# A change to a kernel

A Trainium2 kernel in Tile for eight cores. Each change is traced through the code before it is run; then its result is given, and at the end why.

## The inputs

From the reference program:

~~~python
kernel_name = 'mk_seq_preln_d2_jaxref_r8_2c1e12'
~~~

The reference program's inputs, by name, type and shape, before any split over the cores:

~~~text
L0_attn_x: bfloat16 [8, 1024, 128]
L0_attn_q_w: bfloat16 [128, 128]
L0_attn_k_w: bfloat16 [128, 128]
L0_attn_v_w: bfloat16 [128, 128]
L0_attn_o_w: bfloat16 [128, 128]
L0_attn_cs_w1: bfloat16 [32, 128]
L0_attn_cs_b1: bfloat16 [32]
L0_attn_cs_w2: bfloat16 [16, 32]
L0_attn_cs_b2: bfloat16 [16]
L0_attn_decay_params: bfloat16 [16, 8]
L0_ffn_Wg: bfloat16 [8, 128]
L0_ffn_W1: bfloat16 [8, 352, 128]
L0_ffn_W2: bfloat16 [8, 128, 352]
L0_ffn_W3: bfloat16 [8, 352, 128]
L1_attn_Win: bfloat16 [128, 128]
L1_attn_b_in: bfloat16 [128]
L1_attn_Wg: bfloat16 [128, 128]
L1_attn_bg: bfloat16 [128]
L1_attn_Wout: bfloat16 [128, 128]
L1_attn_bout: bfloat16 [128]
L1_attn_convw: bfloat16 [128, 3]
L1_attn_convb: bfloat16 [128]
L1_attn_A: bfloat16 [128, 16]
L1_attn_Wb: bfloat16 [128, 16]
L1_attn_bb: bfloat16 [16]
L1_attn_Wc: bfloat16 [128, 16]
L1_attn_bc: bfloat16 [16]
L1_attn_Wdt: bfloat16 [128, 128]
L1_attn_bdt: bfloat16 [128]
L1_ffn_gate_w: bfloat16 [8, 128]
L1_ffn_gate_bias: bfloat16 [8]
L1_ffn_w1: bfloat16 [8, 128, 128]
L1_ffn_w3: bfloat16 [8, 128, 128]
L1_ffn_w2: bfloat16 [8, 128, 128]
L1_ffn_sw1: bfloat16 [256, 128]
L1_ffn_sw3: bfloat16 [256, 128]
L1_ffn_sw2: bfloat16 [128, 256]
~~~

## The kernel

This version passes the check below.

~~~python
import numpy as np
from concourse import mybir
BF = mybir.dt.bfloat16
F32 = mybir.dt.float32
I32 = mybir.dt.int32
OP = mybir.AluOpType
AF = mybir.ActivationFunctionType
AX = mybir.AxisListType
P = 128
T = 1024
NE = 8
HID = 352
HOFF = (0, 128, 224)
EPS = 1e-5
def input_shard_spec():
    return {"L0_attn_x": (("core_a", "core_b", "hbm"), None, None)}
def kernel(tc, ins, outs):
    from contextlib import ExitStack
    with ExitStack() as es:
        _Kernel(tc, ins, outs, es).run()
class _Kernel:
    def __init__(self, tc, ins, outs, es):
        self.tc, self.nc, self.ins, self.out = tc, tc.nc, ins, outs[0]
        self.es = es
        ent = es.enter_context
        self.cp = ent(tc.sbuf_pool(name="consts", bufs=1))
        self.wp = ent(tc.sbuf_pool(name="work", bufs=2))
        self.pp = ent(tc.psum_pool(name="pp", bufs=2))
        self.dp = ent(tc.tile_pool(name="dram", bufs=2, space=mybir_space_dram()))
    def ct(self, shape, dt, name):
        return self.cp.tile(list(shape), dt, name=name)
    def _ps(self, tag, bufs):
        return self.pp.tile([P, 512], F32, name=tag, tag=tag, bufs=bufs)
    def A(self):
        return self._ps("ha", 2)
    def B(self):
        return self._ps("hb", 2)
    def C(self):
        return self._ps("hc", 1)
    def LC(self):
        return self._ps("lc", 1)
    def X(self, which="px"):
        return self._ps(which, 1)
    def mm(self, out, lhsT, rhs, start=True, stop=True):
        return self.nc.tensor.matmul(out, lhsT, rhs, start=start, stop=stop)
    def load(self):
        nc, ins = self.nc, self.ins
        ident = np.eye(P, dtype=np.float32)
        cent = ident - 1.0 / P
        ones = np.full((P, P), 1.0 / P, dtype=np.float32)
        import ml_dtypes
        cst = nc.inline_tensor(np.concatenate([ident, cent, ones], 1).astype(ml_dtypes.bfloat16), name="cst")
        tieb = nc.inline_tensor(np.tile(np.arange(7, -1, -1, dtype=np.int32), (P, 4)), name="tieb")
        x = ins["L0_attn_x"][:, :, :].rearrange("b t d -> (b t) d")
        self.xT = self.ct([P, T], BF, "xT")
        self.cst = self.ct([P, 3 * P], BF, "cstt")
        self.I = self.cst[:, 0:P]
        self.CM = self.cst[:, P : 2 * P]
        self.ONE = self.cst[:, 2 * P : 2 * P + 1]
        nat = {}
        self.nat = nat
        q = nc.sync
        def natload(key, shape):
            t = self.ct(shape, BF, "n_" + key)
            q.dma_start(out=t[:], in_=ins[key][:, :])
            nat[key] = t
        def vec(key, n=P):
            return ins[key][:].rearrange("(p o) -> p o", o=1)
        self.cola = self.ct([P, 4], BF, "cola")
        self.colb = self.ct([P, 32], BF, "colb")
        nc.vector.memset(self.cola[:], 0.0)
        nc.vector.memset(self.colb[:], 0.0)
        q.dma_start_transpose(out=self.xT[:, 0:512], in_=x[0:512, :])
        q.dma_start(out=self.cst[:], in_=cst[:, :])
        natload("L0_attn_k_w", [P, P])
        natload("L0_attn_q_w", [P, P])
        natload("L0_attn_cs_w1", [32, P])
        natload("L0_attn_cs_w2", [16, 32])
        q.dma_start(out=self.cola[:, 0:1], in_=ins["L0_attn_decay_params"][:, :].rearrange("h (e o) -> (h e) o", o=1))
        q.dma_start(out=self.cola[0:32, 1:2], in_=vec("L0_attn_cs_b1"))
        self.b2t = self.ct([16, 1], BF, "b2t")
        q.dma_start(out=self.b2t[:], in_=vec("L0_attn_cs_b2"))
        natload("L0_attn_v_w", [P, P])
        natload("L0_attn_o_w", [P, P])
        natload("L0_ffn_Wg", [8, P])
        natload("L1_ffn_gate_w", [8, P])
        self.tieb = self.ct([P, 32], I32, "tieb")
        q.dma_start(out=self.tieb[:], in_=tieb[:, :])
        q.dma_start_transpose(out=self.xT[:, 512:1024], in_=x[512:1024, :])
        def tload(key, shape, src, name=None):
            t = self.ct(shape, BF, "t_" + (name or key))
            q.dma_start_transpose(out=t[:], in_=src)
            return t
        self.W1 = tload("L0_ffn_W1", [P, NE * HID], ins["L0_ffn_W1"][:, :, :].rearrange("e h d -> (e h) d"))
        self.W3 = tload("L0_ffn_W3", [P, NE * HID], ins["L0_ffn_W3"][:, :, :].rearrange("e h d -> (e h) d"))
        w2 = ins["L0_ffn_W2"][:, :, :].rearrange("e d h -> (e d) h")
        self.W2 = self.ct([P, 3, NE * P], BF, "W2")
        q.dma_start_transpose(out=self.W2[:, 0:2, :], in_=w2[:, 0:256])
        q.dma_start_transpose(out=self.W2[:, 2, :], in_=w2[:, 224:352])
        cb = self.colb
        for c, key in ((2, "L1_attn_b_in"), (3, "L1_attn_bg"), (4, "L1_attn_bout"), (5, "L1_attn_convb"), (6, "L1_attn_bdt")):
            q.dma_start(out=cb[:, c : c + 1], in_=vec(key))
        q.dma_start(out=cb[:, 7:10], in_=ins["L1_attn_convw"][:, :])
        q.dma_start(out=cb[:, 10:26], in_=ins["L1_attn_A"][:, :])
        q.dma_start(out=cb[0:16, 26:27], in_=vec("L1_attn_bb"))
        q.dma_start(out=cb[16:32, 26:27], in_=vec("L1_attn_bc"))
        for k in ("Win", "Wg", "Wout", "Wdt"):
            natload("L1_attn_" + k, [P, P])
        self.wbc = self.ct([P, 32], BF, "wbc")
        q.dma_start(out=self.wbc[:, 0:16], in_=ins["L1_attn_Wb"][:, :])
        q.dma_start(out=self.wbc[:, 16:32], in_=ins["L1_attn_Wc"][:, :])
        gb = ins["L1_ffn_gate_bias"][:].rearrange("(a e) -> a e", a=1)
        self.gbb = self.ct([P, 8], BF, "gbb")
        q.dma_start(out=self.gbb[:], in_=gb.to_broadcast([P, 8]))
        flat = lambda k: ins[k][:, :, :].rearrange("e a b -> (e a) b")
        self.V1 = self.ct([P, NE + 2, P], BF, "V1")
        self.V3 = self.ct([P, NE + 2, P], BF, "V3")
        self.V2 = self.ct([P, NE + 2, P], BF, "V2")
        f2 = lambda ap: ap.rearrange("p e d -> p (e d)")
        q.dma_start_transpose(out=f2(self.V1[:, 0:8, :]), in_=flat("L1_ffn_w1"))
        q.dma_start_transpose(out=f2(self.V3[:, 0:8, :]), in_=flat("L1_ffn_w3"))
        q.dma_start_transpose(out=f2(self.V2[:, 0:8, :]), in_=flat("L1_ffn_w2"))
        q.dma_start_transpose(out=f2(self.V1[:, 8:10, :]), in_=ins["L1_ffn_sw1"][:, :])
        q.dma_start_transpose(out=f2(self.V3[:, 8:10, :]), in_=ins["L1_ffn_sw3"][:, :])
        q.dma_start_transpose(out=self.V2[:, 8:10, :], in_=ins["L1_ffn_sw2"][:, :])
    def prep1(self):
        nc, nat = self.nc, self.nat
        act = nc.scalar.activation
        warm = self.ct([P, 1], F32, "warm")
        nc.vector.memset(warm[:], 0.0)
        act(out=warm[:], in_=warm[:], func=AF.Silu)
        self.mhalf = self.ct([P, 8], F32, "mhalf")
        nc.vector.memset(self.mhalf[:], -0.5)
        self.ca = self.ct([P, 4], F32, "ca")
        nc.vector.tensor_copy(self.ca[:], self.cola[:])
        I = self.I
        ps = self.B()
        for i, k in enumerate(("q", "k")):
            self.mm(ps[:, i * P : (i + 1) * P], nat[f"L0_attn_{k}_w"][:], I)
        self.mm(ps[:, 256:288], nat["L0_attn_cs_w1"][:], I[0:32, 0:32])
        self.mm(ps[:, 288:296], nat["L0_ffn_Wg"][:], I[0:8, 0:8])
        self.mm(ps[:, 296:304], nat["L1_ffn_gate_w"][:], I[0:8, 0:8])
        self.qk = self.ct([P, 304], BF, "qk")
        nc.vector.tensor_copy(self.qk[:], ps[:, 0:304])
        self.qT, self.kT, self.csT = self.qk[:, 0:P], self.qk[:, P : 2 * P], self.qk[:, 256:288]
        self.WgT, self.gwT = self.qk[:, 288:296], self.qk[:, 296:304]
        E16 = I[0:16, 0:16].rearrange("k (h o) -> k h o", o=1).to_broadcast([16, 16, 8])
        e16 = self.ct([16, P], BF, "e16")
        nc.vector.tensor_copy(e16[:].rearrange("k (h e) -> k h e", e=8), E16)
        ps = self.B()
        self.mm(ps[0:32, 0:128], nat["L0_attn_cs_w2"][:], e16[:])
        self.mm(ps[:, 128:129], e16[:], self.b2t[:])
        self.cs2 = self.ct([32, P], BF, "cs2")
        nc.vector.tensor_copy(self.cs2[:], ps[0:32, 0:128])
        self.hb2 = self.ct([P, 1], F32, "hb2")
        nc.vector.tensor_scalar(out=self.hb2[:], in0=ps[:, 128:129], scalar1=0.5, scalar2=None, op0=OP.mult)
        self.base = self.ct([P, 3], F32, "base")
        act(out=self.base[:, 0:1], in_=self.ca[:, 0:1], func=AF.Tanh, scale=0.5)
        nc.vector.tensor_scalar(out=self.base[:, 1:2], in0=self.base[:, 0:1], scalar1=0.05, scalar2=0.05, op0=OP.mult, op1=OP.add)
        nc.vector.tensor_scalar(out=self.base[:, 2:3], in0=self.base[:, 0:1], scalar1=0.55, scalar2=0.55, op0=OP.mult, op1=OP.add)
        Rrep = I.rearrange("k (h f o) -> k f h o", f=8, o=1).to_broadcast([P, 8, 16, 8])
        self.vrepw = self.ct([P, 8, P], BF, "vrepw")
        for g in range(2):
            pv = self.A()
            self.mm(pv[:].rearrange("p (f h e) -> p f h e", f=4, e=8), nat["L0_attn_v_w"][:], Rrep[:, 4 * g : 4 * g + 4])
            nc.scalar.copy(out=self.vrepw[:, 4 * g : 4 * g + 4, :].rearrange("p f m -> p (f m)"), in_=pv[:])
        self.owr = self.ct([P, 8, 16, 8], BF, "owr")
        ow = nat["L0_attn_o_w"][:].rearrange("d (h f o) -> d f h o", f=8, o=1).to_broadcast([P, 8, 16, 8])
        nc.vector.tensor_copy(self.owr[:], ow)
        self.orepw = self.ct([P, 8, P], BF, "orepw")
        for g in range(2):
            pv = self.A()
            for f in range(4):
                self.mm(pv[:, f * P : (f + 1) * P], self.owr[:, 4 * g + f].rearrange("d h e -> d (h e)"), I)
            nc.scalar.copy(out=self.orepw[:, 4 * g : 4 * g + 4, :].rearrange("p f m -> p (f m)"), in_=pv[:])
    def prep2(self):
        self.x1 = self.ct([P, T], BF, "x1")
        self.x2 = self.ct([P, T], BF, "x2")
        self.xp = self.ct([P, T + 2], BF, "xp")
        self.z = self.ct([P, T], BF, "z")
        self.gst = self.ct([P, 8], F32, "gst")
        self.hst = self.ct([P, 16], F32, "hst")
    def prep3(self):
        nc, I = self.nc, self.I
        nc.vector.memset(self.W2[0:32, 2, :], 0.0)
    def prep4(self):
        nc, I = self.nc, self.I
        self.cf = self.ct([P, 32], F32, "cf")
        nc.gpsimd.tensor_copy(self.cf[:], self.colb[:])
        self.convd = self.ct([P, 3, P], BF, "convd")
        for k in range(3):
            nc.gpsimd.tensor_scalar(out=self.convd[:, k, :], in0=I, scalar1=self.cf[:, 7 + k : 8 + k], scalar2=None, op0=OP.mult)
        self.gbf = self.ct([P, 2, 8], F32, "gbf")
        nc.gpsimd.tensor_copy(self.gbf[:], self.gbb[:].rearrange("p (o e) -> p o e", o=1).to_broadcast([P, 2, 8]))
        nc.gpsimd.memset(self.xp[:, 0:1], 0.0)
        nc.gpsimd.memset(self.xp[:, T + 1 : T + 2], 0.0)
    def ln(self, x, n, tag, px="px", bufs=2):
        nc, wp = self.nc, self.wp
        J = n // P
        W = 512 if tag == "1" else 256
        pc = self.X(px)
        self.mm(pc[:, 0:n], self.CM, x)
        xc = wp.tile([P, W], BF, name="xc" + tag)
        sq = wp.tile([P, W], BF, name="sq" + tag)
        nc.scalar.copy(out=xc[:, 0:n], in_=pc[:, 0:n])
        nc.scalar.activation(out=sq[:, 0:n], in_=pc[:, 0:n], func=AF.Square)
        pv = self.X(px)
        for j in range(J):
            self.mm(pv[:, j : j + 1], sq[:, j * P : (j + 1) * P], self.ONE)
        v = wp.tile([P, 4], F32, name="lnv" + tag)
        nc.vector.tensor_scalar(out=v[:, 0:J], in0=pv[:, 0:J], scalar1=EPS, scalar2=None, op0=OP.add)
        r = wp.tile([P, 4], BF, name="lnr" + tag)
        nc.gpsimd.tensor_tensor(out=r[:, 0:J], in0=v[:, 0:J], in1=self.mhalf[:, 0:J], op=OP.pow)
        pr = self.X(px)
        for j in range(J):
            self.mm(pr[:, j * P : (j + 1) * P], r[:, j : j + 1].to_broadcast([P, P]), self.I)
        xn = wp.tile([P, W], BF, name="xn" + tag, tag="xn" + tag, bufs=bufs)
        nc.vector.tensor_tensor(out=xn[:, 0:n], in0=xc[:, 0:n], in1=pr[:, 0:n], op=OP.mult)
        return xn
    def pre1(self, c):
        nc, wp = self.nc, self.wp
        act = nc.scalar.activation
        n, t0 = 512, 512 * c
        xn = self.ln(self.xT[:, t0 : t0 + n], n, "1")
        pl = self.X()
        self.mm(pl[0:32, 0:n], self.csT, xn[:])
        pk = self.X("py")
        self.mm(pk[:, 0:n], self.kT, xn[:])
        u = wp.tile([32, n], BF, name="u1")
        act(out=u[:], in_=pl[0:32, 0:n], func=AF.Tanh, bias=self.ca[0:32, 1:2])
        k = wp.tile([P, n], BF, name="k1")
        nc.scalar.copy(out=k[:], in_=pk[:, 0:n])
        pl = self.X()
        self.mm(pl[:, 0:n], self.cs2[:], u[:])
        lam = wp.tile([P, n], F32, name="lam")
        act(out=lam[:], in_=pl[:, 0:n], func=AF.Tanh, scale=0.5, bias=self.hb2[:])
        pq = self.X("py")
        self.mm(pq[:, 0:n], self.qT, xn[:])
        q = wp.tile([P, n], BF, name="q1")
        nc.scalar.copy(out=q[:], in_=pq[:, 0:n])
        nc.vector.tensor_scalar(out=lam[:], in0=lam[:], scalar1=self.base[:, 1:2], scalar2=self.base[:, 2:3], op0=OP.mult, op1=OP.add)
        nc.vector.tensor_scalar(out=lam[:], in0=lam[:], scalar1=0.0, scalar2=0.9995, op0=OP.max, op1=OP.min)
        return [[t[:, 256 * h : 256 * h + 256] for t in (xn, k, q, lam)] for h in range(2)]
    def s1(self, c, xn, k, q, lam):
        nc, wp = self.nc, self.wp
        n, t0 = 256, 256 * c
        po = self.LC()
        b2 = lambda ap: ap.rearrange("p (o t) -> p o t", o=1).to_broadcast([P, 2, n])
        for g in range(4):
            pv = self.A()
            for i in range(2):
                self.mm(pv[:, i * n : (i + 1) * n], self.vrepw[:, 2 * g + i, :], xn)
            vr = wp.tile([P, 2, n], BF, name="vr", bufs=3)
            nc.scalar.copy(out=vr[:].rearrange("p f t -> p (f t)"), in_=pv[:])
            nc.gpsimd.tensor_tensor(out=vr[:], in0=vr[:], in1=b2(k), op=OP.mult)
            S = wp.tile([P, 2, n], BF, name="S", bufs=3)
            for i in range(2):
                f = 2 * g + i
                nc.vector.tensor_tensor_scan(S[:, i, :], lam, vr[:, i, :], 0.0 if c == 0 else self.gst[:, f : f + 1], OP.mult, OP.add)
            if c < 3:
                nc.vector.tensor_copy(self.gst[:, 2 * g : 2 * g + 2], S[:, :, n - 1])
            pr = wp.tile([P, 2, n], BF, name="qS", bufs=2)
            nc.vector.tensor_tensor(out=pr[:], in0=S[:], in1=b2(q), op=OP.mult)
            for i in range(2):
                f = 2 * g + i
                self.mm(po[:, 0:n], self.orepw[:, f, :], pr[:, i, :], start=f == 0, stop=f == 7)
        nc.vector.tensor_tensor(out=self.x1[:, t0 : t0 + n], in0=po[:, 0:n], in1=self.xT[:, t0 : t0 + n], op=OP.add)
    def route(self, xn, n, wT, bias, tag, px="py"):
        nc, wp = self.nc, self.wp
        J = n // P
        sh = [P, J, 8]
        def t(nm, dt=F32):
            return wp.tile([P, 2, 8], dt, name=nm)
        b8 = lambda ap: ap.rearrange("p (j o) -> p j o", o=1).to_broadcast(sh)
        pl = self.X(px)
        for j in range(J):
            self.mm(pl[:, j * 8 : j * 8 + 8], xn[:, j * P : (j + 1) * P], wT)
        plv = pl[:, 0 : J * 8].rearrange("p (j e) -> p j e", e=8)
        m = wp.tile([P, 2], F32, name="rm")
        nc.vector.tensor_reduce(out=m[:, 0:J], in_=plv, axis=AX.X, op=OP.max)
        d = t("rd")
        nc.vector.tensor_tensor(out=d[:, 0:J], in0=plv, in1=b8(m[:, 0:J]), op=OP.subtract)
        th = t("rth")
        nc.scalar.activation(out=th[:, 0:J], in_=d[:, 0:J], func=AF.Tanh, scale=0.5)
        den = t("rden")
        nc.vector.tensor_scalar(out=den[:, 0:J], in0=th[:, 0:J], scalar1=-1.0, scalar2=1.0, op0=OP.mult, op1=OP.add)
        nc.vector.reciprocal(out=den[:, 0:J], in_=den[:, 0:J])
        ex = t("rex")
        nc.vector.scalar_tensor_tensor(out=ex[:, 0:J], in0=th[:, 0:J], scalar=1.0, in1=den[:, 0:J], op0=OP.add, op1=OP.mult)
        Z = wp.tile([P, 2], F32, name="rZ")
        nc.vector.tensor_reduce(out=Z[:, 0:J], in_=ex[:, 0:J], axis=AX.X, op=OP.add)
        rz = wp.tile([P, 2], F32, name="rrz")
        if bias is not None:
            nc.vector.reciprocal(out=rz[:, 0:J], in_=Z[:, 0:J])
            nc.vector.tensor_tensor(out=ex[:, 0:J], in0=ex[:, 0:J], in1=b8(rz[:, 0:J]), op=OP.mult)
            V = t("rV")
            nc.vector.tensor_tensor(out=V[:, 0:J], in0=ex[:, 0:J], in1=bias[:, 0:J], op=OP.add)
        else:
            V = ex
        K = t("rK")
        tb = self.tieb[:, 0 : J * 8].rearrange("p (j e) -> p j e", e=8)
        nc.vector.scalar_tensor_tensor(
            out=K[:, 0:J].bitcast(I32), in0=V[:, 0:J].bitcast(I32), scalar=-8, in1=tb, op0=OP.bitwise_and, op1=OP.bitwise_or
        )
        t8 = t("rt8")
        for j in range(J):
            nc.vector.max(t8[:, j, :], K[:, j, :])
        mk = t("rmk")
        nc.vector.tensor_tensor(out=mk[:, 0:J], in0=K[:, 0:J], in1=t8[:, 0:J, 1:2].to_broadcast(sh), op=OP.is_ge)
        g = wp.tile([P, 2, 8], BF, name="rg")
        if bias is not None:
            nc.vector.tensor_tensor(out=g[:, 0:J], in0=ex[:, 0:J], in1=mk[:, 0:J], op=OP.mult)
        else:
            dn = wp.tile([P, 2], F32, name="rdn")
            nc.vector.tensor_tensor(out=dn[:, 0:J], in0=t8[:, 0:J, 0], in1=t8[:, 0:J, 1], op=OP.add)
            nc.vector.scalar_tensor_tensor(out=dn[:, 0:J], in0=Z[:, 0:J], scalar=1e-20, in1=dn[:, 0:J], op0=OP.mult, op1=OP.add)
            nc.vector.reciprocal(out=rz[:, 0:J], in_=dn[:, 0:J])
            nc.vector.tensor_tensor(out=mk[:, 0:J], in0=ex[:, 0:J], in1=mk[:, 0:J], op=OP.mult)
            nc.vector.tensor_tensor(out=g[:, 0:J], in0=mk[:, 0:J], in1=b8(rz[:, 0:J]), op=OP.mult)
        pt = self.X(px)
        for j in range(J):
            self.mm(pt[0:8, j * P : (j + 1) * P], g[:, j, :], self.I)
        gs = wp.tile([8, 256], BF, name="gs")
        nc.scalar.copy(out=gs[:, 0:n], in_=pt[0:8, 0:n])
        gd = self.dp.tile([8, 256], BF, name="gd")
        nc.sync.dma_start(out=gd[:, 0:n], in_=gs[:, 0:n])
        G = wp.tile([P, 8, 256], BF, name="G" + tag, tag="G" + tag, bufs=2)
        nc.sync.dma_start(out=G[:, :, 0:n], in_=gd[:, 0:n].rearrange("(o a) b -> o a b", o=1).to_broadcast([P, 8, n]))
        return G
    def pre2(self, c):
        xn = self.ln(self.x1[:, 256 * c : 256 * c + 256], 256, "2", "py", bufs=4)
        return xn, self.route(xn, 256, self.WgT, None, "2")
    def s2(self, c, xn, G):
        nc, wp = self.nc, self.wp
        act = nc.scalar.activation
        n, t0 = 256, 256 * c
        po = self.C()
        for e in range(NE):
            nc.gpsimd.tensor_tensor(out=G[:, e, :], in0=G[:, e, :], in1=xn[:], op=OP.mult)
        for r in range(12):
            ej = [divmod(2 * r + i, 3) for i in range(2)]
            w = lambda W, e, j: W[:, e * HID + HOFF[j] : e * HID + HOFF[j] + P]
            pa = self.A()
            for i, (e, j) in enumerate(ej):
                self.mm(pa[:, i * n : (i + 1) * n], w(self.W1, e, j), xn[:])
            s = wp.tile([P, 512], BF, name="sil2", bufs=3)
            act(out=s[:], in_=pa[:], func=AF.Silu)
            pb = self.B()
            for i, (e, j) in enumerate(ej):
                self.mm(pb[:, i * n : (i + 1) * n], w(self.W3, e, j), G[:, e, :])
            h = wp.tile([P, 512], BF, name="h2", bufs=3)
            nc.vector.tensor_tensor(out=h[:], in0=s[:], in1=pb[:], op=OP.mult)
            for i, (e, j) in enumerate(ej):
                self.mm(po[:, 0:n], self.W2[:, j, e * P : (e + 1) * P], h[:, i * n : (i + 1) * n], start=r + i == 0, stop=r == 11 and i == 1)
        nc.vector.tensor_tensor(out=self.x2[:, t0 : t0 + n], in0=po[:, 0:n], in1=self.x1[:, t0 : t0 + n], op=OP.add)
    def post2(self, c):
        nc, wp = self.nc, self.wp
        act = nc.scalar.activation
        n, t0 = 256, 256 * c
        xn3 = self.ln(self.x2[:, t0 : t0 + n], n, "3")
        pw = self.X()
        self.mm(pw[:, 0:n], self.nat["L1_attn_Win"][:], xn3[:])
        self.mm(pw[:, n : 2 * n], self.nat["L1_attn_Wg"][:], xn3[:])
        act(out=self.xp[:, 1 + t0 : 1 + t0 + n], in_=pw[:, 0:n], func=AF.Identity, bias=self.cf[:, 2:3])
        act(out=self.z[:, t0 : t0 + n], in_=pw[:, n : 2 * n], func=AF.Silu, bias=self.cf[:, 3:4])
    def pre3(self, t0, n):
        nc, wp = self.nc, self.wp
        act = nc.scalar.activation
        pu = self.X()
        for k in range(3):
            self.mm(pu[:, 0:n], self.convd[:, k, :], self.xp[:, t0 + k : t0 + k + n], start=k == 0, stop=k == 2)
        u = wp.tile([P, 256], BF, name="u3")
        act(out=u[:, 0:n], in_=pu[:, 0:n], func=AF.Silu, bias=self.cf[:, 5:6])
        pb = self.X()
        self.mm(pb[0:32, 0:n], self.wbc[:], u[:, 0:n])
        self.mm(pb[:, 256 : 256 + n], self.nat["L1_attn_Wdt"][:], u[:, 0:n])
        bc = wp.tile([32, 256], BF, name="bc")
        act(out=bc[:, 0:n], in_=pb[0:32, 0:n], func=AF.Identity, bias=self.cf[0:32, 26:27])
        bcd = self.dp.tile([32, 256], BF, name="bcd")
        nc.sync.dma_start(out=bcd[:, 0:n], in_=bc[:, 0:n])
        rep = wp.tile([P, 32, 256], BF, name="rep", bufs=2)
        for h in range(2):
            for q in range(2):
                i = q * 16 + 8 * h
                nc.sync.dma_start(
                    out=rep[:, i : i + 8, 0:n],
                    in_=bcd[i : i + 8, 0:n].rearrange("(o a) b -> o a b", o=1).to_broadcast([P, 8, n]),
                )
        dt = wp.tile([P, 256], F32, name="dt3", bufs=4)
        act(out=dt[:, 0:n], in_=pb[:, 256 : 256 + n], func=AF.Softplus, bias=self.cf[:, 6:7])
        du = wp.tile([P, 256], BF, name="du3", bufs=4)
        nc.gpsimd.tensor_tensor(out=du[:, 0:n], in0=dt[:, 0:n], in1=u[:, 0:n], op=OP.mult)
        dA = wp.tile([P, 16, 256], F32, name="dA", bufs=2)
        for i in range(16):
            act(out=dA[:, i, 0:n], in_=dt[:, 0:n], func=AF.Exp, scale=self.cf[:, 10 + i : 11 + i])
        return rep, dA, du
    def s3(self, t0, n, rep, dA, du):
        nc, wp = self.nc, self.wp
        act = nc.scalar.activation
        first = t0 == 0
        py = self.LC()
        db = du[:, 0:n].rearrange("p (o t) -> p o t", o=1).to_broadcast([P, 2, n])
        for g in range(4):
            for i in range(2):
                B = rep[:, 4 * g + 2 * i : 4 * g + 2 * i + 2, 0:n]
                nc.gpsimd.tensor_tensor(out=B, in0=B, in1=db, op=OP.mult)
            h = wp.tile([P, 4, 256], BF, name="h3", bufs=3)
            for i in range(4):
                s = 4 * g + i
                nc.vector.tensor_tensor_scan(
                    h[:, i, 0:n], dA[:, s, 0:n], rep[:, s, 0:n], 0.0 if first else self.hst[:, s : s + 1], OP.mult, OP.add
                )
            if t0 + n < T:
                nc.vector.tensor_copy(self.hst[:, 4 * g : 4 * g + 4], h[:, :, n - 1])
            Cr = rep[:, 16 + 4 * g : 20 + 4 * g, 0:n]
            nc.vector.tensor_tensor(out=Cr, in0=Cr, in1=h[:, :, 0:n], op=OP.mult)
            for i in range(4):
                s = 4 * g + i
                self.mm(py[:, 0:n], self.I, rep[:, 16 + s, 0:n], start=s == 0, stop=s == 15)
        ys = wp.tile([P, 256], BF, name="ys")
        nc.vector.tensor_tensor(out=ys[:, 0:n], in0=py[:, 0:n], in1=self.z[:, t0 : t0 + n], op=OP.mult)
        po = self.LC()
        self.mm(po[:, 0:n], self.nat["L1_attn_Wout"][:], ys[:, 0:n])
        x3 = wp.tile([P, 256], BF, name="x3")
        nc.vector.scalar_tensor_tensor(
            out=x3[:, 0:n], in0=po[:, 0:n], scalar=self.cf[:, 4:5], in1=self.x2[:, t0 : t0 + n], op0=OP.add, op1=OP.add
        )
        return x3
    def pre4(self, t0, n, x3):
        xn = self.ln(x3[:, 0:n], n, "4", "py", bufs=3)
        return xn, self.route(xn, n, self.gwT, self.gbf, "4")
    def s4(self, t0, n, x3, xn, G):
        nc, wp = self.nc, self.wp
        act = nc.scalar.activation
        J = n // P
        po = self.C()
        pov = po[:, 0 : J * P].rearrange("p (j d) -> p j d", d=P)
        for j in range(J):
            self.mm(pov[:, j, :], x3[:, j * P : (j + 1) * P], self.I, start=j == 0, stop=False)
        for e in range(0, NE, 2):
            xb = xn[:, 0:n].rearrange("p (o t) -> p o t", o=1).to_broadcast([P, 2, n])
            nc.gpsimd.tensor_tensor(out=G[:, e : e + 2, 0:n], in0=G[:, e : e + 2, 0:n], in1=xb, op=OP.mult)
        for e0 in (8, 0, 2, 4, 6):
            pa = self.A()
            for i in range(2):
                self.mm(pa[:, i * n : (i + 1) * n], self.V1[:, e0 + i, :], xn[:, 0:n])
            s = wp.tile([P, 512], BF, name="sil4", bufs=2)
            act(out=s[:, 0 : 2 * n], in_=pa[:, 0 : 2 * n], func=AF.Silu)
            pb = self.B()
            for i in range(2):
                self.mm(pb[:, i * n : (i + 1) * n], self.V3[:, e0 + i, :], G[:, e0 + i, 0:n] if e0 < NE else xn[:, 0:n])
            h = wp.tile([P, 512], BF, name="h4", bufs=2)
            nc.vector.tensor_tensor(out=h[:, 0 : 2 * n], in0=s[:, 0 : 2 * n], in1=pb[:, 0 : 2 * n], op=OP.mult)
            for i in range(2):
                for j in range(J):
                    self.mm(
                        pov[:, j, :], h[:, i * n + j * P : i * n + (j + 1) * P], self.V2[:, e0 + i, :],
                        start=False, stop=e0 == 6 and i == 1 and j == J - 1,
                    )
        src = wp.tile([P, J, P], BF, name=f"snd{J}")
        nc.scalar.copy(out=src[:], in_=pov)
        self.emit_out(t0 // P, J, src)
    def emit_out(self, j0, J, src):
        nc, tc = self.nc, self.tc
        dst = self.wp.tile([P, 8, J, P], BF, name=f"every{J}", bufs=1)[:]
        with tc.collective(replica_groups=[list(range(8))], shared_outs=[dst], sems=1) as cc:
            (recv,) = cc.sems
            cc.remote_dma_broadcast_einops(dst, src[:], remote_sem=recv, repeat="R p j f -> S p R j f")
            cc.wait_inc(recv, 16, acquire=[dst])
        o = self.out[:, :, :].rearrange("b (j p) d -> p b j d", p=P)
        for j in range(J):
            nc.sync.dma_start(out=o[:, :, j0 + j, :], in_=dst[:, :, j, :])
    def run(self):
        self.load()
        self.prep1()
        self.prep2()
        ch = ((0, 128), (128, 256), (384, 256), (640, 256), (896, 128))
        p1, p2, p3, p4 = {}, {}, {}, {}
        def a1(c):
            p1[2 * c], p1[2 * c + 1] = self.pre1(c)
        def m1(c):
            self.s1(c, *p1.pop(c))
        def a2(c):
            p2[c] = self.pre2(c)
        def m2(c):
            self.s2(c, *p2.pop(c))
            self.post2(c)
        def a3(c):
            p3[c] = self.pre3(*ch[c])
        def m3(c):
            x3 = self.s3(*ch[c], *p3.pop(c))
            p4[c] = (x3, *self.pre4(*ch[c], x3))
        def m4(c):
            self.s4(*ch[c], *p4.pop(c))
        a1(0)
        m1(0)
        a1(1)
        a2(0)
        m1(1)
        self.prep3()
        a2(1)
        m1(2)
        self.prep4()
        a2(2)
        m1(3)
        m2(0)
        a3(0)
        a2(3)
        m2(1)
        a3(1)
        m3(0)
        m2(2)
        a3(2)
        m3(1)
        m4(0)
        m2(3)
        a3(3)
        a3(4)
        m3(2)
        m4(1)
        m3(3)
        m4(2)
        m3(4)
        m4(3)
        m4(4)
def mybir_space_dram():
    import concourse.bass as bass
    return bass.MemoryType.DRAM
~~~

## The check

Each version is built for the chip and then run in the instruction-level simulator with its race detector on. The run must end, and the outputs must be finite and agree with the reference within bounds. A version can fail by a data race, a semaphore race, a deadlock, NaN or inf, wrong values, a read of memory that it has not written, or a refusal by the build. The simulator fills memory that was never written with NaN and refuses most reads of bytes that still belong to an earlier tile. Tile gives a tile its slot at its first write; tiles of one tag take their slots in the order in which the code first writes them, while other ready work may be reordered; a deadlock over slots is found when the kernel is built.

## Change 1, to the kernel above

~~~diff
--- before.py
+++ after.py
@@ -200,22 +200,22 @@
         W = 512 if tag == "1" else 256
         pc = self.X(px)
         self.mm(pc[:, 0:n], self.CM, x)
+        pr = self.X("py") if n > 256 else pc
+        o = 0 if n > 256 else 256
+        sq = wp.tile([P, W], BF, name="sq" + tag)
+        nc.scalar.activation(out=sq[:, 0:n], in_=pc[:, 0:n], func=AF.Square)
         xc = wp.tile([P, W], BF, name="xc" + tag)
-        sq = wp.tile([P, W], BF, name="sq" + tag)
         nc.scalar.copy(out=xc[:, 0:n], in_=pc[:, 0:n])
-        nc.scalar.activation(out=sq[:, 0:n], in_=pc[:, 0:n], func=AF.Square)
-        pv = self.X(px)
-        for j in range(J):
-            self.mm(pv[:, j : j + 1], sq[:, j * P : (j + 1) * P], self.ONE)
+        for j in range(J):
+            self.mm(pr[:, o + j : o + j + 1], sq[:, j * P : (j + 1) * P], self.ONE)
         v = wp.tile([P, 4], F32, name="lnv" + tag)
-        nc.vector.tensor_scalar(out=v[:, 0:J], in0=pv[:, 0:J], scalar1=EPS, scalar2=None, op0=OP.add)
+        nc.vector.tensor_scalar(out=v[:, 0:J], in0=pr[:, o : o + J], scalar1=EPS, scalar2=None, op0=OP.add)
         r = wp.tile([P, 4], BF, name="lnr" + tag)
         nc.gpsimd.tensor_tensor(out=r[:, 0:J], in0=v[:, 0:J], in1=self.mhalf[:, 0:J], op=OP.pow)
-        pr = self.X(px)
-        for j in range(J):
-            self.mm(pr[:, j * P : (j + 1) * P], r[:, j : j + 1].to_broadcast([P, P]), self.I)
+        for j in range(J):
+            self.mm(pr[:, o + j * P : o + (j + 1) * P], r[:, j : j + 1].to_broadcast([P, P]), self.I)
         xn = wp.tile([P, W], BF, name="xn" + tag, tag="xn" + tag, bufs=bufs)
-        nc.vector.tensor_tensor(out=xn[:, 0:n], in0=xc[:, 0:n], in1=pr[:, 0:n], op=OP.mult)
+        nc.vector.tensor_tensor(out=xn[:, 0:n], in0=xc[:, 0:n], in1=pr[:, o : o + n], op=OP.mult)
         return xn
     def pre1(self, c):
         nc, wp = self.nc, self.wp
@@ -330,14 +330,15 @@
     def pre2(self, c):
         xn = self.ln(self.x1[:, 256 * c : 256 * c + 256], 256, "2", "py", bufs=4)
         return xn, self.route(xn, 256, self.WgT, None, "2")
-    def s2(self, c, xn, G):
+    def s2(self, c, half, xn, G, po=None):
         nc, wp = self.nc, self.wp
         act = nc.scalar.activation
         n, t0 = 256, 256 * c
-        po = self.C()
-        for e in range(NE):
+        if half == 0:
+            po = self.C()
+        for e in range(4 * half, 4 * half + 4):
             nc.gpsimd.tensor_tensor(out=G[:, e, :], in0=G[:, e, :], in1=xn[:], op=OP.mult)
-        for r in range(12):
+        for r in range(6 * half, 6 * half + 6):
             ej = [divmod(2 * r + i, 3) for i in range(2)]
             w = lambda W, e, j: W[:, e * HID + HOFF[j] : e * HID + HOFF[j] + P]
             pa = self.A()
@@ -352,6 +353,8 @@
             nc.vector.tensor_tensor(out=h[:], in0=s[:], in1=pb[:], op=OP.mult)
             for i, (e, j) in enumerate(ej):
                 self.mm(po[:, 0:n], self.W2[:, j, e * P : (e + 1) * P], h[:, i * n : (i + 1) * n], start=r + i == 0, stop=r == 11 and i == 1)
+        if half == 0:
+            return xn, G, po
         nc.vector.tensor_tensor(out=self.x2[:, t0 : t0 + n], in0=po[:, 0:n], in1=self.x1[:, t0 : t0 + n], op=OP.add)
     def post2(self, c):
         nc, wp = self.nc, self.wp
@@ -386,9 +389,15 @@
                     out=rep[:, i : i + 8, 0:n],
                     in_=bcd[i : i + 8, 0:n].rearrange("(o a) b -> o a b", o=1).to_broadcast([P, 8, n]),
                 )
-        dt = wp.tile([P, 256], F32, name="dt3", bufs=4)
-        act(out=dt[:, 0:n], in_=pb[:, 256 : 256 + n], func=AF.Softplus, bias=self.cf[:, 6:7])
-        du = wp.tile([P, 256], BF, name="du3", bufs=4)
+        w = wp.tile([P, 256], F32, name="w3")
+        nc.scalar.copy(out=w[:, 0:n], in_=pb[:, 256 : 256 + n])
+        return u, rep, w
+    def exp3(self, t0, n, u, rep, w):
+        nc, wp = self.nc, self.wp
+        act = nc.scalar.activation
+        dt = wp.tile([P, 256], F32, name="dt3", bufs=2)
+        act(out=dt[:, 0:n], in_=w[:, 0:n], func=AF.Softplus, bias=self.cf[:, 6:7])
+        du = wp.tile([P, 256], BF, name="du3", bufs=2)
         nc.gpsimd.tensor_tensor(out=du[:, 0:n], in0=dt[:, 0:n], in1=u[:, 0:n], op=OP.mult)
         dA = wp.tile([P, 16, 256], F32, name="dA", bufs=2)
         for i in range(16):
@@ -482,44 +491,57 @@
             self.s1(c, *p1.pop(c))
         def a2(c):
             p2[c] = self.pre2(c)
-        def m2(c):
-            self.s2(c, *p2.pop(c))
+        def ma(c):
+            p2[c] = self.s2(c, 0, *p2[c])
+        def mb(c):
+            self.s2(c, 1, *p2.pop(c))
             self.post2(c)
         def a3(c):
             p3[c] = self.pre3(*ch[c])
+        def e3(c):
+            p3[c] = self.exp3(*ch[c], *p3[c])
         def m3(c):
             x3 = self.s3(*ch[c], *p3.pop(c))
             p4[c] = (x3, *self.pre4(*ch[c], x3))
         def m4(c):
             self.s4(*ch[c], *p4.pop(c))
         a1(0)
+        a1(1)
         m1(0)
-        a1(1)
         a2(0)
         m1(1)
+        a2(1)
         self.prep3()
-        a2(1)
+        self.prep4()
+        ma(0)
+        mb(0)
+        a3(0)
         m1(2)
-        self.prep4()
         a2(2)
+        ma(1)
+        e3(0)
+        m3(0)
+        mb(1)
+        a3(1)
         m1(3)
-        m2(0)
-        a3(0)
         a2(3)
-        m2(1)
-        a3(1)
-        m3(0)
-        m2(2)
-        a3(2)
+        ma(2)
+        e3(1)
         m3(1)
         m4(0)
-        m2(3)
-        a3(3)
-        a3(4)
+        mb(2)
+        a3(2)
+        ma(3)
+        e3(2)
         m3(2)
         m4(1)
+        mb(3)
+        a3(3)
+        e3(3)
         m3(3)
+        a3(4)
         m4(2)
+        e3(4)
         m3(4)
         m4(3)
         m4(4)
~~~

### Trace

1. The hunks in order.
 - `ln`: `pv` goes. `pr` becomes the `py` bank when n > 256, and otherwise columns 256 onward of `pc`. The `sq` activation now precedes the `xc` copy.
 - `s2`: split by `half`, with tag `hc` (`po`) carried from half 0 to half 1. G products run four experts per half and rounds run six per half.
 - `pre3`/`exp3`: Softplus, `du` and Exp move into `exp3`. There is a new tag `w3` [P,256] F32, and `dt3` and `du3` fall from 4 to 2 slots.
 - `run`: new helpers `ma`, `mb` and `e3`, and a new order of calls.

2. `ln` bounds. With n=512, `o`=0 and `pr` is 512 columns of `py`. With n=256, `o`=256, the variance sits in columns 256 and 257, and the broadcast fills 256..511, which ends exactly at the 2 KiB bank. With n=128 it fills 256..383. All fit.

3. Does sharing one bank for `pc` and `pr` break anything? Each matmul is its own start/stop group. The Trainium skill's PSUM page says `first_mm` clears bits over the bank, not data, so columns 0..255 keep their values, and no open group lives there. The `xc` copy reads `pc[:, 0:n]` on ScalarE while TensorE may want column 256. Both accesses are to one tile, and Tile orders same-bank accesses of different engines within a tensor. `v` reads column 256 before the broadcast overwrites it, an overlap that is tracked too. This closes.

4. Do the tags `px`/`py` in `pre1` form a cycle? The first writes are `pc` (px), `pr` (py), `pl` (px), `pk` (py), then a second `pl` (px) and `pq` (py). `pl` waits for `sq` and `xc`. `pk` waits for `xn` to be read out of `pr`, and `pk`'s matmul needs `xn` anyway. No cycle.

5. `s2` arguments. `ma` calls `s2(c, 0, xn, G)` and stores (xn, G, po). `mb` calls `s2(c, 1, xn, G, po)`. Half 0 covers r=0..5, which `divmod(2r+i, 3)` maps to e=0..3, and G is scaled for e=0..3. Half 1 covers r=6..11, e=4..7, scaled in that half. `start=r + i == 0` fires only at r=0, and `stop` only at r=11, i=1. The sum stays in one bank that no other tile uses. The arithmetic holds.

6. `pre3`/`exp3`. `w` is written by `nc.scalar.copy` from `pb[:, 256 : 256 + n]` and read in `exp3`. `u3` has the pool's 2 slots, and each `a3` is followed by its `e3` before two more `a3` calls. `prep4` now precedes `a3(0)`, so `cf`, `convd` and `xp`'s column 0 exist. `a3(1)` reads `xp` up to column 385, which is token 384, and `post2(1)` wrote tokens through 511. Space: `w3` adds 2 KiB per partition, while `dt3` and `du3` give back 3 KiB.

7. Other tags over the new order. G2 (2 slots): `a2(0)`, `a2(1)`, then `mb(0)` ends the first before `a2(2)`, and `mb(1)` ends the second before `a2(3)`. G4 and `x3`: at most two live, since `m4(0)` precedes `m3(2)`. `rep` and `dA` are consumed before their third use. `lc` is taken and finished inside each `s1` or `s3`.

8. Tag `hc` has one slot: `return self._ps("hc", 1)`. Its first writes run in the order `ma(0)`, `ma(1)`, `ma(2)`, then `m4(0)`. For c=0, `ma(0)` and `mb(0)` are adjacent. For c=1, `e3(0)` and `m3(0)` stand between, and neither calls `C()`. For c=2 the list is `ma(2)`, `e3(1)`, `m3(1)`, `m4(0)`, `mb(2)`. `s4` opens with `po = self.C()` and writes it by `self.mm(pov[:, j, :], x3[...], self.I, ...)`. That write needs the slot held by `ma(2)`'s `po`, whose last accessors are `mb(2)`'s matmuls and its final `tensor_tensor`.

9. Can `mb(2)` be scheduled ahead of `m4(0)` to free the slot? Its data do not depend on `m4(0)`, so the question is its shared tags. Both use `hb` (`self.B()`, 2 slots), whose tiles must be first written in code order: five `pb` tiles of `s4`, then six of `mb(2)`.

10. Run `s4` with its `po` blocked. For e0=8, `pa`, `s`, `pb` and `h` complete, and `h4` slot 1 is held because its only readers are matmuls into `pov` with `start=False`, which follow the blocked first write. For e0=0, `h4` slot 2 is held likewise. For e0=2, `h` is the third tile of `h4` (bufs=2) and cannot be written. So `pb` number 3 is not consumed and holds one `hb` slot. For e0=4, `pb` number 4 can be written and holds the second slot. `pb` number 5 (e0=6) finds no slot.

11. `mb(2)`'s first `pb` comes after `pb` number 5 in `hb` order, so it cannot be written. Without it no `h2` of r=6 exists, r=6 to 11 never accumulate into `po`, and the `x2` addition that last reads `po` never runs. The `hc` slot is never freed. The cycle is: `s4`'s `po` waits for `mb(2)`; `mb(2)`'s `pb` waits for `s4`'s `pb` 3 to 5; those wait for `h4`; `h4` waits for `s4`'s `po`.

12. Does reordering of ready work escape it? Delaying `s4` altogether does not help, since `mb(2)`'s `pb` would still stand behind `s4`'s in `hb`, and `ha` carries the same order. `ma(3)`, `m4(1)`, `mb(3)` repeat the pattern.

13. Weighing: the `ln` bank sharing, the argument plumbing, the spaces and the moved reads all close. The single `hc` slot held from `ma(2)` to `mb(2)` across `m4(0)` closes a cycle under every allowed schedule. The forecast is a deadlock over slots, found while the kernel is being built.

Verdict before the run: it deadlocks (chance of passing: 3 in 100).

### Result

The version deadlocked.

~~~text
concourse.bass_interp.DeadlockException: Deadlock detected!
Tile hc_1503 (needed by I-1504, InstMatmult from kernel.py::45) is waiting for a slot of tag 'hc' (without tag= or offset=, a tile's tag is its name) of pool 'pp' (bufs=1); all of that tag's slots are held by hc_1291.
Tile h4_1541 (needed by I-1542, InstTensorTensor from kernel.py::462) is waiting for a slot of tag 'h4' (without tag= or offset=, a tile's tag is its name) of pool 'work' (bufs=2); all of that tag's slots are held by h4_1517, h4_1529.
Tile hb_1562 (needed by I-1563, InstMatmult from kernel.py::45) is waiting for a slot of tag 'hb' (without tag= or offset=, a tile's tag is its name) of pool 'pp' (bufs=2); all of that tag's slots are held by hb_1538, hb_1550.
Tile sil4_1560 (needed by I-1561, InstActivation from kernel.py::457) is waiting for a slot of tag 'sil4' (without tag= or offset=, a tile's tag is its name) of pool 'work' (bufs=2); all of that tag's slots are held by sil4_1536, sil4_1548.
Tile ha_1630 (needed by I-1631, InstMatmult from kernel.py::45) is waiting for a slot of tag 'ha' (without tag= or offset=, a tile's tag is its name) of pool 'pp' (bufs=2); all of that tag's slots are held by ha_1557, ha_1618.
Tile sil2_1621 (needed by I-1622, InstActivation from kernel.py::348) is waiting for a slot of tag 'sil2' (without tag= or offset=, a tile's tag is its name) of pool 'work' (bufs=3); all of that tag's slots are held by sil2_1585, sil2_1597, sil2_1609.
If the tiles on a line above must be live at the same time, raise bufs= for their tag or give some of them another tag.
Core 0, ins I-1519, InstMatmult from kernel.py::45 deadlocked waiting for instruction I-1504, InstMatmult from kernel.py::45 to start in instruction I-1519
Core 0, ins I-1520, InstMatmult from kernel.py::45 deadlocked waiting for instruction I-1519, InstMatmult from kernel.py::45 to start in instruction I-1520
[cut]
~~~

## Trying a fix

Steps 8 to 12 found this. The message matches: hc_1503 is `s4`'s `po` behind `hc_1291` from `ma(2)`; h4_1541 and hb_1562 are `s4`'s third `h` and fifth `pb`. A repair must end `mb` before the next `m4`, also at `ma(3)`, `m4(1)`, `mb(3)`.

~~~diff
--- before.py
+++ after.py
@@ -529,12 +529,12 @@
         e3(1)
         m3(1)
+        mb(2)
         m4(0)
-        mb(2)
         a3(2)
         ma(3)
         e3(2)
         m3(2)
+        mb(3)
         m4(1)
-        mb(3)
         a3(3)
         e3(3)
~~~

Every `hc` tile now gets its last use before the next `C()` tile is written, with the halves and `exp3` kept. `m4(0)` still precedes `m3(2)`, and `m4(1)` precedes `m3(3)`, so `G4` and `x3` hold two live tiles at most. No tile grows. What remains is a fault hidden behind the deadlock, in the shared `ln` bank or in the split `pre3`; both were recounted and look sound. Chance of passing: 88 in 100.

The patched version passed the check.

The run confirms that the new order builds and passes; it was not run on a chip. It cures the fault and gives up the placing of `m4(0)` and `m4(1)` between the halves. Neither swap was tested alone. "A repair must end `mb` before the next `m4`" is too strong: `m4(0)` above `ma(2)`, and `m4(1)` above `ma(3)`, would also keep `C()` out from between the halves.

## Why change 1 failed

The rule that decides the case is stated with the check: tiles of one tag are first written in the order of the code. It holds for `hb` as well as for `hc`, so half 1 cannot overtake `s4`. The slot counts are in the code. Before the change, the undivided `s2` inside `m2` took `hc` and finished with it before the next call of `C()`.

On a chip. The build stops while the instructions are being ordered, so no program exists and nothing reaches a chip.

The trace in hindsight. Step 8 decided it by listing the `hc` users in code order as far as `m4(0)` and `mb(2)`, and steps 9 to 11 closed the cycle through `hb` and `h4`. Step 10 left out `sil4`, which also fills.

Step 5 is false in "in one bank that no other tile uses": `s4`'s `po` has the same tag and slot, as step 8 then says.

The result confirms step 12's answer that reordering does not free `m4(0)`. Its claim that `ma(3)`, `m4(1)`, `mb(3)` repeat the pattern was not run on its own: the first build stopped, and the patched version swaps both places at once. The patched version keeps the `ln` and `exp3` changes, so the doubts closed in steps 2 to 4 and 6 did not fail there. No second fault showed.

To carry over. When a stage holding a one-slot accumulator is split in two calls, list every user of that tag in code order. If one falls between the halves, the second half must be able to finish before it: the second half must not need that user's data, nor stand in another shared tag behind tiles that cannot all be written, or that hold all of that tag's slots, until that user has the slot.
